# A change to a kernel

A Trainium2 kernel in raw Bass. Each change is traced through the code before it is run; then its result is given, and at the end why.

## The inputs

From the reference program:

~~~python
kernel_name = 'mk_cond_resid_d4_seqx_r8_704b70'
~~~

The reference program's inputs, by name, type and shape:

~~~text
x: float32 [8, 128, 512]
itok_B_0_7: int32 [8]
itok_B_0_2: int32 [8]
itok_Bx16_0_63: int32 [8, 16]
itok_B_207_1644: int32 [8]
itok_B_0_23: int32 [8]
L0_cond_W: float32 [512, 512]
L0_cond_Wr: float32 [8, 512]
L0_cond_A: float32 [8, 16, 512]
L0_cond_B: float32 [8, 512, 16]
L1_cond_W: float32 [512, 512]
L1_cond_lora_A: float32 [5, 512, 32]
L1_cond_lora_B_w: float32 [512, 32]
L2_cond_Wq: float32 [4096, 512]
L2_cond_Wk: float32 [1024, 512]
L2_cond_Wv: float32 [1024, 512]
L2_cond_Wo: float32 [512, 4096]
L2_cond_q_norm_w: float32 [128]
L2_cond_k_norm_w: float32 [128]
L2_cond_k_cache: float32 [64, 32, 8, 128]
L2_cond_v_cache: float32 [64, 32, 8, 128]
L3_cond_W: float32 [512, 512]
L3_cond_b: float32 [512]
L3_cond_lora_As: float32 [32, 512, 16]
L3_cond_lora_Bs: float32 [32, 16, 512]
~~~

## The kernel

This version passes the check below. Parts that the changes do not touch are left out, as marked.

~~~python
from contextlib import ExitStack
import numpy as np
import concourse.bass as bass
from concourse import mybir
FP32 = mybir.dt.float32
FP32R = mybir.dt.float32r
BF16 = mybir.dt.bfloat16
I32 = mybir.dt.int32
U32 = mybir.dt.uint32
ALU = mybir.AluOpType
ACT = mybir.ActivationFunctionType
B, T, DM = 8, 128, 512
P = 128
KC = DM // P
E, R0 = 8, 16
R1, R3 = 32, 16
HQ, HK, D = 32, 8, 128
REP = HQ // HK
PAGES, PSIZE, NPP = 64, 32, 16
L = NPP * PSIZE
NK = L + T
KT = NK // P
N_IT = HK * B
EPS = 1e-6
LANG_BIAS, SCALING0, SCALING1, SCALING3 = 5.0, 2.0, 0.5, 2.0
MASKED = -1e30
WG = 5120
NPIECE = 8
WPIECE = WG // NPIECE
W_Q, W_KV, W_O = 0, KC * REP * D, KC * (REP * D + 2 * D)
W_BASE0, W_AR, W_BASE1, W_BASE3 = 0, KC * DM, W_O, W_O
AR = E * R0 + E
TWO_PI = 2 * np.pi
# ... lines 34 to 36 left out
ROUND = float(1.5 * 2**23)
PI_BELOW = float(np.float32(3.1415925))
def ge(eng, sem, value):
    if isinstance(value, int) and value <= 0:
        return
    eng.wait_ge(sem, value)
def wait_apart(eng, sem, value, passed):
    eng.wait_ge(sem, value)
    if not isinstance(value, int):
        eng.sem_inc(passed, 1)
def matmul3(pe, out, lhs, rhs, start, stop):
    pe.matmul(out, lhs[0], rhs[0], start=start, stop=False)
    pe.matmul(out, lhs[0], rhs[1], start=False, stop=False)
    return pe.matmul(out, lhs[1], rhs[0], start=False, stop=stop)
def f32(ap):
    return ap.bitcast(FP32)
def build(nc, x, xT, W, a1, b1, a3, b3, bcat0, bias3, kc, vc, q_w, k_w, inv_freq, ids, out):
    ctx = ExitStack()
    with ctx:
        def sb(name, shape, dt=FP32):
            return ctx.enter_context(nc.sbuf_tensor(name, shape, dt))
        def sem(name):
            return ctx.enter_context(nc.semaphore(name))
        resid = sb("resid", [P, B, DM])
        xTr = sb("xTr", [P, B, KC, T])
        WH = sb("WH", [P, 2 * WG], FP32R)
        WL = sb("WL", [P, 2 * WG], FP32R)
        Wraw = sb("Wraw", [P, WPIECE])
        ident = sb("ident", [P, P])
        tabs = sb("tabs", [P, B, 4, D])
        mask_all = sb("mask_all", [P, B, L], BF16)
        mask = sb("mask", [P, NK], BF16)
        idrow = sb("idrow", [1, 2 * B + B * NPP], I32)
        biasb = sb("biasb", [P, DM])
        neg_half = sb("neg_half", [P, 8])
        XH = sb("XH", [P, KC, T], FP32R)
        XL = sb("XL", [P, KC, T], FP32R)
        Kraw = sb("Kraw", [P, L // P, D])
        Vraw = sb("Vraw", [P, KT, D])
        VH = sb("VH", [P, KT, D], FP32R)
        VL = sb("VL", [P, KT, D], FP32R)
        KTH = sb("KTH", [P, NK], FP32R)
        KTL = sb("KTL", [P, NK], FP32R)
        QTH = sb("QTH", [P, REP * T], FP32R)
        QTL = sb("QTL", [P, REP * T], FP32R)
        rt1 = sb("rt1", [P, (REP + 1) * D])
        rt2 = sb("rt2", [P, (REP + 1) * D])
        roped = sb("roped", [P, (REP + 1) * D])
        knew = sb("knew", [P, D])
        S = sb("S", [P, REP, NK])
        PH = sb("PH", [P, 2, REP * T], FP32R)
        PL = sb("PL", [P, 2, REP * T], FP32R)
        OH = sb("OH", [P, REP * T], FP32R)
        OL = sb("OL", [P, REP * T], FP32R)
# ... lines 91 to 98 left out
        SP = [ctx.enter_context(nc.psum_tensor(f"SP{i}", [P, 1024], FP32)) for i in range(2)]
        PP = [ctx.enter_context(nc.psum_tensor(f"PP{i}", [P, 512], FP32)) for i in range(2)]
        MA = ctx.enter_context(nc.psum_tensor("MA", [P, 512], FP32))
        MB = ctx.enter_context(nc.psum_tensor("MB", [P, 512], FP32))
        def wcol(piece):
            return ((piece + NPIECE) % (2 * NPIECE)) * WPIECE
        passed = sem("passed")
        def split(eng, hi, lo, src, hi_done, count):
            eng.tensor_copy(hi, src).then_inc(hi_done, 1)
            wait_apart(eng, hi_done, count, passed)
            return eng.tensor_tensor(lo, src, f32(hi), ALU.subtract)
        setup(nc, sem, locals())
# ... lines 111 to 114 left out
def setup(nc, sem, v):
    ident, tabs, mask_all, mask, neg_half, WH, WL, Wraw = (
        v[k] for k in ("ident", "tabs", "mask_all", "mask", "neg_half", "WH", "WL", "Wraw"))
    ang, turns, red = (v["S"][:, i, 0:B * D // 2].rearrange("p (b f) -> p b f", b=B) for i in range(3))
    cosv = v["S"][:, 3, 0:B * D // 2].rearrange("p (b f) -> p b f", b=B)
    sinv = v["rt2"][:, 0:B * D // 2].rearrange("p (b f) -> p b f", b=B)
    redc = v["roped"][:, 0:B * D // 2].rearrange("p (b f) -> p b f", b=B)
    keyno = v["rt1"][:, 0:L]
    invf = v["knew"][:, 0:D // 2]
    qw, kw = v["rt1"][:, 512:640], v["Kraw"][:, 0, :]
    seqi = v["Kraw"][:, 1, 0:B].bitcast(I32)
    seqf, pos, tokno = (v["Kraw"][:, 2, 16 * i:16 * i + B] for i in range(3))
    loaded, w_loaded, const, w_high, w_low, step, sin_done, cos_done, tok_in = (
        sem(f"setup_{n}") for n in ("loaded", "w_loaded", "const", "w_high", "w_low", "step", "sin", "cos", "tok"))
    ids = v["ids"]
    n_ids = 2 * B + B * NPP
    with nc.Block() as block:
        @block.sync
        def _(sp):
            for i in range(NPIECE):
                if i:
                    sp.wait_ge(w_low, i)
                sp.dma_start(Wraw[:, :], v["W"][0, :, i * WPIECE:(i + 1) * WPIECE]).then_inc(w_loaded, 16)
            sp.wait_ge(w_loaded, 16 * NPIECE)
        @block.scalar
        def _(act):
            for dst, src in (
                (seqi, ids[n_ids:n_ids + B].partition_broadcast(P)),
                (invf, v["inv_freq"].partition_broadcast(P)),
                (qw, v["q_w"].partition_broadcast(P)),
                (kw, v["k_w"].partition_broadcast(P)),
                (v["xTr"][:, :, :, :], v["xT"]),
                (v["resid"][:, :, :], v["x"].rearrange("b t d -> t b d")),
                (v["biasb"][:, :], v["bias3"].partition_broadcast(P)),
                (v["idrow"][:, :], ids[0:n_ids].rearrange("(a n) -> a n", a=1)),
            ):
                act.dma_start(dst, src).then_inc(loaded, 16)
            act.wait_ge(step, 8)
            act.activation(sinv, red, ACT.Sin).then_inc(sin_done, 1)
            act.wait_ge(step, 12)
            act.activation(cosv, redc, ACT.Sin).then_inc(cos_done, 1)
            act.wait_ge(loaded, 16 * 8)
        @block.gpsimd
        def _(pool):
            pool.iota(keyno, pattern=[[1, L]], base=0, channel_multiplier=0,
                      allow_small_or_imprecise_dtypes=True).then_inc(const, 1)
            pool.iota(tokno[:, 0:1], pattern=[[0, 1]], base=0, channel_multiplier=1,
                      allow_small_or_imprecise_dtypes=True).then_inc(const, 1)
            pool.memset(ident[:, :], 0.0).then_inc(tok_in, 1)
            wait_apart(pool, tok_in, 1, v["passed"])
            pool.affine_select(out=ident[:, :], in_=ident[:, :], compare_op=ALU.not_equal, fill=1.0, base=0,
                               pattern=[[-1, P]], channel_multiplier=1)
            pool.memset(neg_half[:, :], -0.5)
            pool.memset(mask[:, :], 0.0)
            for i in range(NPIECE):
                wait_apart(pool, w_loaded, 16 * (i + 1), v["passed"])
                c = v["wcol"](i)
                v["split"](pool, WH[:, c:c + WPIECE], WL[:, c:c + WPIECE], Wraw[:, :], w_high, i + 1).then_inc(w_low, 1)
        @block.vector
        def _(dve):
            count = [0]
            def done(ins):
                count[0] += 1
                ins.then_inc(step, 1)
                dve.wait_ge(step, count[0])
            half = [P, B, D // 2]
            dve.wait_ge(loaded, 16 * 8)
            dve.wait_ge(const, 2)
            done(dve.tensor_copy(seqf, seqi))
            done(dve.tensor_scalar(pos, seqf, tokno[:, 0:1], None, ALU.add))
            done(dve.tensor_tensor(ang, pos.unsqueeze(2).broadcast_to(half), invf.unsqueeze(1).broadcast_to(half),
                                   ALU.mult))
            done(dve.tensor_scalar(turns, ang, float(1 / TWO_PI), ROUND, ALU.mult, ALU.add))
            done(dve.tensor_scalar(turns, turns, ROUND, None, ALU.subtract))
            done(dve.scalar_tensor_tensor(out=red, in0=turns, scalar=-C1, in1=ang, op0=ALU.mult, op1=ALU.add))
            done(dve.scalar_tensor_tensor(out=ang, in0=turns, scalar=-C2, in1=red, op0=ALU.mult, op1=ALU.add))
            done(dve.scalar_tensor_tensor(out=red, in0=turns, scalar=-C3, in1=ang, op0=ALU.mult, op1=ALU.add))
            done(dve.tensor_scalar(redc, red, float(np.pi / 2), None, ALU.add))
            done(dve.tensor_scalar(turns, redc, PI_BELOW, -TWO_PI, ALU.is_gt, ALU.mult))
            done(dve.tensor_tensor(redc, redc, turns, ALU.add))
            done(dve.tensor_scalar(redc, redc, PI_BELOW, -PI_BELOW, ALU.min, ALU.max))
            dve.wait_ge(sin_done, 1)
            dve.wait_ge(cos_done, 1)
            full = [P, B, 2, D // 2]
            for n, (trig, w) in enumerate(((cosv, qw), (sinv, qw), (cosv, kw), (sinv, kw))):
                dve.tensor_tensor(tabs[:, :, n, :].rearrange("p b (a f) -> p b a f", a=2),
                                  trig.unsqueeze(2).broadcast_to(full),
                                  w.rearrange("p (a f) -> p a f", a=2).unsqueeze(1).broadcast_to(full), ALU.mult)
            for b in range(B):
                dve.tensor_scalar(mask_all[:, b, :], keyno, seqf[:, b:b + 1], MASKED, ALU.is_ge, ALU.mult)
def layer0(nc, sem, v):
    resid, xTr, XH, XL, WH, WL, Wraw, ident = (v[k] for k in ("resid", "xTr", "XH", "XL", "WH", "WL", "Wraw", "ident"))
    SP, PP, MA, MB = v["SP"], v["PP"], v["MA"], v["MB"]
    NH = E * R0
    h_all = v["S"][:, :, :].rearrange("p a b -> p (a b)")[:, 0:B * NH].rearrange("p (b n) -> p b n", b=B)
# ... lines 210 to 212 left out
        small[:, 64 * i:64 * i + B * E].rearrange("p (b e) -> p b e", b=B) for i in range(6))
    topi = v["roped"][:, 0:B * E].bitcast(U32).rearrange("p (b e) -> p b e", b=B)
    lang_i = v["roped"][:, 64:64 + B].bitcast(I32)
    lang, diff, ediff, esum, w0, w1 = (v["roped"][:, 128 + 16 * i:128 + 16 * i + B] for i in range(6))
    hg = v["knew"]
    BH, BL = v["PH"][:, 0, :], v["PL"][:, 0, :]
    Braw = v["Kraw"][:, :, :].rearrange("p a b -> p (a b)")
    HH, HL = v["OH"][:, 0:NH], v["OL"][:, 0:NH]
    names = ("x_high", "x_split", "w_loaded", "w_high", "w_low", "base_done", "read", "loaded", "b_high", "b_split",
             "enum", "step", "exp", "gated", "hT", "hT_high", "hT_split", "lora_done", "added")
    (x_high, x_split, w_loaded, w_high, w_low, base_done, read, loaded, b_high, b_split,
     enum_done, step, exp_done, gated, hT_done, hT_high, hT_split, lora_done, added) = (sem(f"l0_{n}") for n in names)
    n_ids = 2 * B + B * NPP
    w = WG
    with nc.Block() as block:
        @block.sync
        def _(sp):
            sp.dma_start(lang_i, v["ids"][n_ids + B:n_ids + 2 * B].partition_broadcast(P)).then_inc(loaded, 16)
            sp.dma_start(Braw, v["bcat0"]).then_inc(loaded, 16)
            for i in range(NPIECE):
                if i:
                    sp.wait_ge(w_low, i)
                sp.dma_start(Wraw[:, :], v["W"][1, :, i * WPIECE:(i + 1) * WPIECE]).then_inc(w_loaded, 16)
            sp.wait_ge(loaded, 32)
        @block.gpsimd
        def _(pool):
            pool.iota(enum, pattern=[[0, B], [1, E]], base=0, channel_multiplier=0,
                      allow_small_or_imprecise_dtypes=True).then_inc(enum_done, 1)
            wait_apart(pool, loaded, 32, v["passed"])
            v["split"](pool, BH, BL, Braw, b_high, 1).then_inc(b_split, 1)
            with pool.Fori(0, B) as b:
                wait_apart(pool, base_done, b, v["passed"])
                v["split"](pool, XH[:, :, :], XL[:, :, :], xTr[:, bass.ds(b, 1), :, :], x_high, b + 1)\
                    .then_inc(x_split, 1)
                wait_apart(pool, w_loaded, 16 * b + 16, v["passed"])
                v["split"](pool, WH[:, bass.ds(b * WPIECE, WPIECE)], WL[:, bass.ds(b * WPIECE, WPIECE)], Wraw[:, :],
                           w_high, b + 1).then_inc(w_low, 1)
        @block.tensor
        def _(pe):
            with pe.Fori(0, B) as b:
                pe.wait_ge(x_split, b + 1)
                pe.wait_ge(read, 2 * b)
                for c in range(KC):
                    base = w + W_BASE0 + c * DM
                    matmul3(pe, SP[0][:, 0:DM], (XH[:, c, :], XL[:, c, :]), (WH[:, base:base + DM], WL[:, base:base + DM]),
                            c == 0, c == KC - 1)
                for c in range(KC):
                    ar = w + W_AR + c * AR
                    last = matmul3(pe, SP[1][:, 0:AR], (XH[:, c, :], XL[:, c, :]), (WH[:, ar:ar + AR], WL[:, ar:ar + AR]),
                                   c == 0, c == KC - 1)
                last.then_inc(base_done, 1)
            pe.wait_ge(b_split, 1)
            with pe.Fori(0, B) as b:
                pe.wait_ge(gated, b + 1)
                pe.transpose(PP[0][:, 0:P], hg[:, :], ident[:, :]).then_inc(hT_done, 1)
                pe.wait_ge(hT_split, b + 1)
                pe.wait_ge(added, b)
                matmul3(pe, SP[0][:, 0:DM], (HH, HL), (BH, BL), True, True).then_inc(lora_done, 1)
        @block.scalar
        def _(act):
            act.wait_ge(step, 5)
            act.activation(ediff, diff, ACT.Exp).then_inc(exp_done, 1)
            with act.Fori(0, B) as b:
                act.wait_ge(hT_done, b + 1)
                act.activation(HH, PP[0][:, 0:P], ACT.Copy).then_inc(hT_high, 1)
        @block.vector
        def _(dve):
            with dve.Fori(0, B) as b:
                dve.wait_ge(base_done, b + 1)
                row = resid[:, bass.ds(b, 1), :].rearrange("p a d -> p (a d)")
                dve.tensor_tensor(row, SP[0][:, 0:DM], row, ALU.add).then_inc(read, 1)
                hl = h_all[:, bass.ds(b, 1), :].rearrange("p a d -> p (a d)")
                dve.tensor_copy(hl, SP[1][:, 0:NH])
                dve.tensor_copy(logits[:, bass.ds(b, 1), :].rearrange("p a d -> p (a d)"), SP[1][:, NH:AR])\
                    .then_inc(read, 1)
            dve.wait_ge(read, 2 * B)
            dve.wait_ge(loaded, 32)
            dve.wait_ge(enum_done, 1)
            count = [0]
            def done(ins):
                count[0] += 1
                ins.then_inc(step, 1)
                dve.wait_ge(step, count[0])
            all8 = [P, B, E]
            done(dve.tensor_copy(lang, lang_i))
            done(dve.tensor_tensor(onehot, enum, lang.unsqueeze(2).broadcast_to(all8), ALU.is_equal))
            done(dve.scalar_tensor_tensor(out=logits, in0=onehot, scalar=LANG_BIAS, in1=logits, op0=ALU.mult,
                                          op1=ALU.add))
            for b in range(B):
                ins = dve.max(top[:, b, :], logits[:, b, :])
            done(ins)
            done(dve.tensor_tensor(diff, top[:, :, 1], top[:, :, 0], ALU.subtract))
            for b in range(B):
                ins = dve.max_index(topi[:, b, :], top[:, b, :], logits[:, b, :])
            done(ins)
            dve.tensor_copy(idf, topi)
            dve.wait_ge(exp_done, 1)
            done(dve.tensor_scalar(esum, ediff, 1.0, None, ALU.add))
            done(dve.reciprocal(w0, esum))
            done(dve.tensor_tensor(w1, w0, ediff, ALU.mult))
            dve.tensor_tensor(gates, enum, idf[:, :, 0:1].broadcast_to(all8), ALU.is_equal)
            done(dve.tensor_tensor(g2, enum, idf[:, :, 1:2].broadcast_to(all8), ALU.is_equal))
            done(dve.tensor_tensor(gates, gates, w0.unsqueeze(2).broadcast_to(all8), ALU.mult))
            done(dve.tensor_tensor(g2, g2, w1.unsqueeze(2).broadcast_to(all8), ALU.mult))
            done(dve.tensor_tensor(gates, gates, g2, ALU.add))
            done(dve.tensor_scalar(gates, gates, SCALING0, None, ALU.mult))
            with dve.Fori(0, B) as b:
                dve.wait_ge(hT_done, b)
                dve.tensor_tensor(hg[:, :].rearrange("p (e r) -> p e r", e=E),
                                  h_all[:, bass.ds(b, 1), :].rearrange("p a (e r) -> p (a e) r", e=E),
                                  gates[:, bass.ds(b, 1), :].rearrange("p a e -> p (a e)").unsqueeze(2)
                                  .broadcast_to([P, E, R0]), ALU.mult).then_inc(gated, 1)
                dve.wait_ge(hT_high, b + 1)
                dve.tensor_tensor(HL, PP[0][:, 0:P], f32(HH), ALU.subtract).then_inc(hT_split, 1)
                dve.wait_ge(lora_done, b + 1)
                row = resid[:, bass.ds(b, 1), :].rearrange("p a d -> p (a d)")
                dve.tensor_tensor(row, SP[0][:, 0:DM], row, ALU.add).then_inc(added, 1)
def lora_layer(nc, sem, v, name, a_rows, rank, b_of, id_at, scaling, wbase, out):
    resid, xTr, XH, XL, WH, WL, ident = (v[k] for k in ("resid", "xTr", "XH", "XL", "WH", "WL", "ident"))
    SP, PP, MA, MB = v["SP"], v["PP"], v["MA"], v["MB"]
    Araw = v["Kraw"]
    Braw = v["Vraw"][:, 0:KC, :].rearrange("p a b -> p (a b)")
    AH, AL = (v[k][:, :].rearrange("p (c r) -> p c r", c=KC) for k in ("QTH", "QTL"))
    BH, BL = v["PH"][:, 0, :], v["PL"][:, 0, :]
    xs, xo, y = v["S"][:, 0, 0:DM], v["S"][:, 1, 0:DM], v["S"][:, 2, 0:DM]
    LH, LL = v["OH"][:, 0:T], v["OL"][:, 0:T]
    names = ("zero", "loaded", "ab_high", "ab_split", "x_copied", "x_biased", "xT", "xT_high", "xT_split", "low",
             "low_high", "low_split", "base", "y", "yT", "kept", "stored")
# ... lines 341 to 343 left out
    def row(b):
        return resid[:, bass.ds(b, 1), :].rearrange("p a d -> p (a d)")
    with nc.Block() as block:
        @block.sync
        def _(sp):
            sp.wait_ge(zeroed, 2)
            with sp.Fori(0, B) as b:
                wait_apart(sp, ab_split, 2 * b, v["passed"])
                a = sp.value_load(v["idrow"][0:1, bass.ds(b + id_at, 1)], min_val=0, max_val=a_rows.shape[0] - 1)
                sp.dma_start(Araw[:, :, 0:rank],
                             a_rows[bass.ds(a, 1), :, :, :].rearrange("a p c r -> p (a c) r")).then_inc(loaded, 16)
                if last_layer:
                    src = v["b3"][bass.ds(a, 1), :, :].rearrange("a r n -> (a r) n")
                else:
                    src = v["b1"]
                sp.dma_start(Braw[0:rank, :], src).then_inc(loaded, 16)
                if last_layer:
                    sp.wait_ge(y_done, b + 1)
                    sp.dma_start(out[bass.ds(b, 1), :, :].rearrange("a t d -> (a t) d"), y).then_inc(stored, 16)
            if last_layer:
                sp.wait_ge(stored, 16 * B)
        @block.gpsimd
        def _(pool):
            pool.memset(Araw[:, :, :], 0.0).then_inc(zeroed, 1)
            pool.memset(Braw, 0.0).then_inc(zeroed, 1)
            with pool.Fori(0, B) as b:
                wait_apart(pool, loaded, 32 * b + 32, v["passed"])
                wait_apart(pool, base_done, b, v["passed"])
                v["split"](pool, AH, AL, Araw[:, :, :], ab_high, 2 * b + 1).then_inc(ab_split, 1)
                v["split"](pool, BH, BL, Braw, ab_high, 2 * b + 2).then_inc(ab_split, 1)
                if not last_layer:
                    wait_apart(pool, y_done, b + 1, v["passed"])
                    pool.tensor_copy(row(b), y).then_inc(kept, 1)
        @block.scalar
        def _(act):
            with act.Fori(0, B) as b:
                act.wait_ge(y_done, b)
                act.wait_ge(xT_done, b)
                act.activation(xs, row(b), ACT.Copy).then_inc(x_copied, 1)
                act.wait_ge(xT_done, b + 1)
                act.wait_ge(base_done, b)
                act.activation(XH[:, :, :].rearrange("p c t -> p (c t)"), MA[:, :], ACT.Copy).then_inc(xT_high, 1)
                act.wait_ge(low_done, b + 1)
                act.activation(LH, MB[:, 0:T], ACT.Copy, scale=scaling).then_inc(low_high, 1)
                if not last_layer:
                    act.wait_ge(yT_done, b + 1)
                    act.activation(xTr[:, bass.ds(b, 1), :, :].rearrange("p a c t -> p (a c t)"), PP[0][:, :],
                                   ACT.Copy).then_inc(kept, 1)
        @block.vector
        def _(dve):
            with dve.Fori(0, B) as b:
                if last_layer:
                    ge(dve, y_done, b)
                    dve.tensor_tensor(xo, row(b), v["biasb"][:, :], ALU.add).then_inc(x_biased, 1)
                dve.wait_ge(xT_high, b + 1)
                dve.tensor_tensor(XL[:, :, :].rearrange("p c t -> p (c t)"), MA[:, :],
                                  f32(XH[:, :, :]).rearrange("p c t -> p (c t)"), ALU.subtract).then_inc(xT_split, 1)
                dve.wait_ge(low_high, b + 1)
                dve.scalar_tensor_tensor(out=LL, in0=MB[:, 0:T], scalar=scaling, in1=f32(LH), op0=ALU.mult,
                                         op1=ALU.subtract).then_inc(low_split, 1)
                dve.wait_ge(base_done, b + 1)
                if last_layer:
                    dve.wait_ge(x_biased, b + 1)
                    dve.wait_ge(stored, 16 * b)
                    dve.tensor_tensor(y, SP[0][:, 0:DM], xo, ALU.add).then_inc(y_done, 1)
                else:
                    dve.wait_ge(kept, 2 * b)
                    dve.wait_ge(x_copied, b + 1)
                    dve.tensor_tensor(y, SP[0][:, 0:DM], xs, ALU.add).then_inc(y_done, 1)
        @block.tensor
        def _(pe):
            with pe.Fori(0, B) as b:
                pe.wait_ge(x_copied, b + 1)
                for c in range(KC):
                    last = pe.transpose(MA[:, c * T:(c + 1) * T], xs[:, c * P:(c + 1) * P], ident[:, :])
                last.then_inc(xT_done, 1)
                pe.wait_ge(xT_split, b + 1)
                pe.wait_ge(ab_split, 2 * b + 2)
                for c in range(KC):
                    last = matmul3(pe, MB[:, 0:T], (AH[:, c, :], AL[:, c, :]), (XH[:, c, :], XL[:, c, :]), c == 0,
                                   c == KC - 1)
                last.then_inc(low_done, 1)
                pe.wait_ge(y_done, b)
                for c in range(KC):
                    at = wbase + c * DM
                    matmul3(pe, SP[0][:, 0:DM], (XH[:, c, :], XL[:, c, :]), (WH[:, at:at + DM], WL[:, at:at + DM]), c == 0,
                            False)
                pe.wait_ge(low_split, b + 1)
                matmul3(pe, SP[0][:, 0:DM], (LH, LL), (BH, BL), False, True).then_inc(base_done, 1)
                if not last_layer:
                    pe.wait_ge(y_done, b + 1)
                    pe.wait_ge(kept, 2 * b)
                    for c in range(KC):
                        last = pe.transpose(PP[0][:, c * T:(c + 1) * T], y[:, c * P:(c + 1) * P], ident[:, :])
                    last.then_inc(yT_done, 1)
def attention(nc, sem, v):
    (resid, xTr, XH, XL, WH, WL, Wraw, ident, tabs, mask_all, mask, Kraw, Vraw, VH, VL, KTH, KTL, QTH, QTL, rt1, rt2,
     roped, knew, S, PH, PL, OH, OL, squares, ssq, var, rstd, mx, nbias, rsum, rinv, SP, PP, MA, MB, idrow,
     neg_half) = (v[k] for k in (
         "resid xTr XH XL WH WL Wraw ident tabs mask_all mask Kraw Vraw VH VL KTH KTL QTH QTL rt1 rt2 "
         "roped knew S PH PL OH OL squares ssq var rstd mx nbias rsum rinv SP PP MA MB idrow neg_half").split())
    kc, vc, W = v["kc"], v["vc"], v["W"]
    names = ("k_loaded v_loaded mask_loaded w_loaded w_high w_split x_high x_split v_high v_split q_proj kv_proj "
             "kT kT_high kT_split q_stats q_mults q_roped q_var q_rstd kv_read k_mults k_roped k_var k_rstd k_ready "
             "qT qT_high qT_split knT knT_high knT_split scores masked nbias exps rinv probs pT p_high p_split pv "
             "o_high o_split o_proj o_added").split()
    s = dict(zip(names, (sem(f"a_{n}") for n in names)))
    (k_loaded, v_loaded, mask_loaded, w_loaded, w_high, w_split, x_high, x_split, v_high, v_split, q_proj, kv_proj,
     kT_done, kT_high, kT_split, q_stats, q_mults, q_roped, q_var, q_rstd, kv_read, k_mults, k_roped, k_var, k_rstd,
     k_ready, qT_done, qT_high, qT_split, knT_done, knT_high, knT_split, scored, masked, nbias_done, exp_done,
     rinv_done, probs, pT_done, p_high, p_split, pv_done, o_high, o_split, o_proj, o_added) = (s[n] for n in names)
    QW = REP * D
    AHEAD = NPIECE + 1
    def batch_row(b):
        return resid[:, bass.ds(b, 1), :].rearrange("p a d -> p (a d)")
    with nc.Block() as block:
        @block.sync
        def _(sp):
            def load_pages(j, raw, cache, loaded):
                for n in range(NPP):
                    page = sp.value_load(idrow[0:1, bass.ds(2 * B + (j % B) * NPP + n, 1)], min_val=0,
                                         max_val=PAGES - 1)
                    q = n % 4
                    sp.dma_start(raw[PSIZE * q:PSIZE * (q + 1), n // 4, :],
                                 cache[bass.ds((j // B) * PAGES + page, 1), :, :].rearrange("a k d -> (a k) d"))\
                        .then_inc(loaded, 16)
            def load_piece(i):
                p = i + NPIECE
                sp.dma_start(Wraw[:, :], W[bass.ds(p // NPIECE, 1), :, bass.ds((p % NPIECE) * WPIECE, WPIECE)]
                             .rearrange("g p n -> p (g n)")).then_inc(w_loaded, 16)
            def load_mask(j):
                sp.dma_start(mask[:, 0:L], mask_all[:, bass.ds(j % B, 1), :].rearrange("p a n -> p (a n)"))\
                    .then_inc(mask_loaded, 16)
            def loads(i):
                wait_apart(sp, kT_done, i + 1, v["passed"])
                load_pages(i + 1, Kraw, kc, k_loaded)
                ge(sp, w_split, i + 1)
                load_piece(i + AHEAD)
                wait_apart(sp, v_split, i + 1, v["passed"])
                load_pages(i + 1, Vraw, vc, v_loaded)
                ge(sp, masked, REP * i + REP)
                load_mask(i + 1)
            load_pages(0, Kraw, kc, k_loaded)
            load_piece(NPIECE)
            load_pages(0, Vraw, vc, v_loaded)
            load_mask(0)
            with sp.Fori(0, N_IT - 1) as i:
                loads(i)
        @block.gpsimd
        def _(pool):
            def split_x(j):
                wait_apart(pool, kv_proj, j, v["passed"]) if not isinstance(j, int) or j else None
                v["split"](pool, XH[:, :, :], XL[:, :, :], xTr[:, bass.ds(j % B, 1), :, :], x_high, j + 1)\
                    .then_inc(x_split, 1)
            def split_piece(i, count):
                wait_apart(pool, w_loaded, 16 * count, v["passed"])
                c = ((i + 2 * NPIECE) % (2 * NPIECE)) * WPIECE
                v["split"](pool, WH[:, bass.ds(c, WPIECE)], WL[:, bass.ds(c, WPIECE)], Wraw[:, :], w_high, count)\
                    .then_inc(w_split, 1)
            def step(i, last=False):
                wait_apart(pool, v_loaded, 16 * NPP * (i + 1), v["passed"])
                wait_apart(pool, kv_read, i + 1, v["passed"])
                wait_apart(pool, pv_done, KT * i, v["passed"]) if not isinstance(i, int) or i else None
                v["split"](pool, VH[:, :, :], VL[:, :, :], Vraw[:, :, :], v_high, i + 1).then_inc(v_split, 1)
                if not last:
                    ge(pool, o_proj, i - 1)
                    split_piece(i + AHEAD, i + 2)
                for h in range(REP):
                    wait_apart(pool, rinv_done, REP * i + h + 1, v["passed"])
                    pool.tensor_scalar(S[:, h, :], S[:, h, :], rinv[:, h:h + 1], 1.0, ALU.mult, ALU.mult)\
                        .then_inc(probs, 1)
                if not last:
                    norms(i + 1)
                    split_x(i + 2)
            def norms(j):
                wait_apart(pool, q_var, j + 1, v["passed"])
                pool.tensor_tensor(rstd[:, 0:REP], var[:, 0:REP], neg_half[:, 0:REP], ALU.pow).then_inc(q_rstd, 1)
                wait_apart(pool, k_var, j + 1, v["passed"])
                pool.tensor_tensor(rstd[:, REP:REP + 1], var[:, REP:REP + 1], neg_half[:, 0:1], ALU.pow)\
                    .then_inc(k_rstd, 1)
            split_x(0)
            split_piece(NPIECE, 1)
            norms(0)
            split_x(1)
            step(0)
            with pool.Fori(1, N_IT - 1) as i:
                step(i)
            step(N_IT - 1, last=True)
        @block.scalar
        def _(act):
            def q_squares(j):
                act.wait_ge(q_mults, j + 1)
                for h in range(REP):
                    last = act.activation(squares[:, h * D:(h + 1) * D], MA[:, h * D:(h + 1) * D], ACT.Square,
                                          accum_out=ssq[:, h:h + 1])
                last.then_inc(q_stats, 1)
            def kv(j):
                act.wait_ge(k_mults, j + 1)
                ge(act, v_split, j)
                act.activation(Vraw[:, KT - 1, :], MA[:, D:2 * D], ACT.Copy)
                act.activation(squares[:, QW:QW + D], MA[:, 0:D], ACT.Square, accum_out=ssq[:, REP:REP + 1])\
                    .then_inc(kv_read, 1)
            def kT(j):
                act.wait_ge(kT_done, j + 1)
                ge(act, scored, REP * j)
                act.activation(KTH[:, 0:L], MB[:, :], ACT.Copy).then_inc(kT_high, 1)
            def qT(j):
                act.wait_ge(qT_done, j + 1)
                act.activation(QTH[:, :], MB[:, :], ACT.Copy).then_inc(qT_high, 1)
            def knT(j):
                act.wait_ge(knT_done, j + 1)
                act.activation(KTH[:, L:NK], PP[1][:, 0:T], ACT.Copy).then_inc(knT_high, 1)
            def exp(i, h):
                act.wait_ge(nbias_done, REP * i + h + 1)
                act.activation(S[:, h, :], S[:, h, :], ACT.Exp, bias=nbias[:, h:h + 1], scale=rstd[:, h:h + 1],
                               accum_out=rsum[:, h:h + 1]).then_inc(exp_done, 1)
            def pT(i, t):
                act.wait_ge(pT_done, KT * i + t + 1)
                ge(act, pv_done, KT * i + t - 1)
                act.activation(PH[:, t % 2, :], PP[t % 2][:, :], ACT.Copy).then_inc(p_high, 1)
            def o(i):
                act.wait_ge(pv_done, KT * i + KT)
                ge(act, o_proj, i)
                act.activation(OH[:, :], MA[:, :], ACT.Copy).then_inc(o_high, 1)
            def step(i, last=False):
                exp(i, 0)
                exp(i, 1)
                if not last:
                    q_squares(i + 1)
                exp(i, 2)
                exp(i, 3)
                if not last:
                    kv(i + 1)
                    kT(i + 1)
                for t in range(KT):
                    pT(i, t)
                if not last:
                    qT(i + 1)
                    knT(i + 1)
                o(i)
            q_squares(0)
            kv(0)
            kT(0)
            qT(0)
            knT(0)
            step(0)
            with act.Fori(1, N_IT - 1) as i:
                step(i)
            step(N_IT - 1, last=True)
        @block.vector
        def _(dve):
            def rope(j, at, n, src, table, read, summed):
# ... lines 596 to 598 left out
                H = D // 2
# ... lines 600 to 624 left out
            def kT(j):
                dve.wait_ge(kT_high, j + 1)
                dve.tensor_tensor(KTL[:, 0:L], MB[:, :], f32(KTH[:, 0:L]), ALU.subtract).then_inc(kT_split, 1)
# ... lines 628 to 699 left out
        def _(pe):
            def w_half(j):
                return ((j // B) % 2) * WG
# ... lines 703 to 705 left out
            def q_project(j):
                pe.wait_ge(x_split, j + 1)
                if not isinstance(j, int) or j:
                    ge(pe, w_split, j)
                ge(pe, o_split, j - 1)
                for c in range(KC):
                    last = matmul3(pe, MA[:, :], (XH[:, c, :], XL[:, c, :]), weights(j, W_Q + c * QW, QW), c == 0,
                                   c == KC - 1)
                last.then_inc(q_proj, 1)
            def kv_project(j):
                pe.wait_ge(q_stats, j + 1)
                pe.wait_ge(q_mults, j + 1)
                for c in range(KC):
                    last = matmul3(pe, MA[:, 0:2 * D], (XH[:, c, :], XL[:, c, :]), weights(j, W_KV + c * 2 * D, 2 * D),
                                   c == 0, c == KC - 1)
                last.then_inc(kv_proj, 1)
            def k_transpose(j):
                pe.wait_ge(k_loaded, 16 * NPP * (j + 1))
                ge(pe, o_added, j - 1)
                if isinstance(j, int) and j == 1:
                    pe.wait_ge(qT_split, 1)
                for t in range(L // P):
                    last = pe.transpose(MB[:, t * P:(t + 1) * P], Kraw[:, t, :], ident[:, :])
                last.then_inc(kT_done, 1)
            def q_transpose(j):
                pe.wait_ge(q_roped, j + 1)
                pe.wait_ge(kT_split, j + 1)
                for h in range(REP):
                    last = pe.transpose(MB[:, h * T:(h + 1) * T], roped[:, h * D:(h + 1) * D], ident[:, :])
                last.then_inc(qT_done, 1)
            def kn_transpose(j):
                pe.wait_ge(k_ready, j + 1)
                ge(pe, p_split, KT * (j - 1) + 4)
                pe.transpose(PP[1][:, 0:T], knew[:, :], ident[:, :]).then_inc(knT_done, 1)
            def score(i, h):
                if h == 0:
# ... lines 742 to 746 left out
                matmul3(pe, SP[h % 2][:, 0:L], qs, (KTH[:, 0:L], KTL[:, 0:L]), True, True)
                matmul3(pe, SP[h % 2][:, L:NK], qs, (KTH[:, L:NK], KTL[:, L:NK]), True, True).then_inc(scored, 1)
            def p_transpose(i, t):
                if t == 0:
# ... lines 751 to 757 left out
            def pv(i, t, last_step=False):
                pe.wait_ge(p_split, KT * i + t + 1)
                if t == 0:
                    pe.wait_ge(v_split, i + 1)
                    if not last_step:
                        pe.wait_ge(kv_read, i + 2)
# ... lines 764 to 766 left out
                matmul3(pe, MA[:, :], (VH[:, t, :], VL[:, t, :]), (PH[:, t % 2, :], PL[:, t % 2, :]), t == 0,
                        t == KT - 1).then_inc(pv_done, 1)
            def o_project(i):
                pe.wait_ge(o_split, i + 1)
# ... lines 771 to 805 left out
def kernel(**inputs):
# ... lines 807 to 809 left out
    def chunks(w):
        return w.T.reshape(-1, P, w.shape[0]).transpose(1, 0, 2)
    f = np.float32
    W = np.zeros((HK + 2, P, WG), f)
# ... lines 814 to 819 left out
        rows = slice(g * REP * D, (g + 1) * REP * D)
        kv = np.concatenate([a["L2_cond_Wk"][g * D:(g + 1) * D], a["L2_cond_Wv"][g * D:(g + 1) * D]], 0)
# ... lines 822 to 825 left out
    arrays = {
# ... lines 827 to 829 left out
        "a1": np.ascontiguousarray(a["L1_cond_lora_A"].reshape(-1, KC, P, R1).transpose(0, 2, 1, 3)),
        "b1": np.ascontiguousarray(a["L1_cond_lora_B_w"].T),
        "a3": np.ascontiguousarray(a["L3_cond_lora_As"].reshape(-1, KC, P, R3).transpose(0, 2, 1, 3)),
        "b3": np.ascontiguousarray(a["L3_cond_lora_Bs"]),
        "bcat0": np.ascontiguousarray(a["L0_cond_B"].transpose(0, 2, 1).reshape(E * R0, DM)),
        "bias3": np.ascontiguousarray(a["L3_cond_b"]),
        "kc": np.ascontiguousarray(a["L2_cond_k_cache"].transpose(2, 0, 1, 3)).reshape(HK * PAGES, PSIZE, D),
        "vc": np.ascontiguousarray(a["L2_cond_v_cache"].transpose(2, 0, 1, 3)).reshape(HK * PAGES, PSIZE, D),
        "q_w": np.ascontiguousarray(a["L2_cond_q_norm_w"]),
        "k_w": np.ascontiguousarray(a["L2_cond_k_norm_w"]),
        "inv_freq": f(1) / half_pow,
        "ids": np.concatenate([a["itok_B_0_2"], a["itok_B_0_23"], a["itok_Bx16_0_63"].reshape(-1),
                               a["itok_B_207_1644"], a["itok_B_0_7"]]),
    }
    nc = bacc.Bacc("TRN2", target_bir_lowering=False, num_devices=1)
    args = {k: nc.dram_tensor(f"in_{k}", x.shape, mybir.dt.from_np(x.dtype), kind="ExternalInput").ap()
            for k, x in arrays.items()}
    out = nc.dram_tensor("out_0", (B, T, DM), FP32, kind="ExternalOutput").ap()
    build(nc, out=out, **args)
# ... lines 849 to 851 left out
~~~

## The check

Each version is built for the chip and then run in the instruction-level simulator with its race detector on. The run must end, and the outputs must be finite and agree with the reference within bounds. A version can fail by a data race, a semaphore race, a deadlock, NaN or inf, wrong values, a read of memory that it has not written, or a refusal by the build. The simulator fills memory that was never written with NaN and refuses most reads of bytes that still belong to an earlier tile.

## Change 1, to the kernel above

~~~diff
--- before.py
+++ after.py
@@ -20,6 +20,7 @@
 L = NPP * PSIZE
 NK = L + T
 KT = NK // P
+KCT = L // P
 N_IT = HK * B
 EPS = 1e-6
 LANG_BIAS, SCALING0, SCALING1, SCALING3 = 5.0, 2.0, 0.5, 2.0
@@ -50,7 +51,7 @@
     return pe.matmul(out, lhs[1], rhs[0], start=False, stop=stop)
 def f32(ap):
     return ap.bitcast(FP32)
-def build(nc, x, xT, W, a1, b1, a3, b3, bcat0, bias3, kc, vc, q_w, k_w, inv_freq, ids, out):
+def build(nc, x, xT, W, a1, b1, a3, b3, bcat0, bias3, kv_cache, table, q_w, k_w, inv_freq, ids, out):
     ctx = ExitStack()
     with ctx:
         def sb(name, shape, dt=FP32):
@@ -66,13 +67,14 @@
         tabs = sb("tabs", [P, B, 4, D])
         mask_all = sb("mask_all", [P, B, L], BF16)
         mask = sb("mask", [P, NK], BF16)
-        idrow = sb("idrow", [1, 2 * B + B * NPP], I32)
+        idrow = sb("idrow", [1, 2 * B], I32)
+        key_rows = sb("key_rows", [P, N_IT * KCT], U32)
+        rows = sb("rows", [P, KCT], U32)
         biasb = sb("biasb", [P, DM])
         neg_half = sb("neg_half", [P, 8])
         XH = sb("XH", [P, KC, T], FP32R)
         XL = sb("XL", [P, KC, T], FP32R)
-        Kraw = sb("Kraw", [P, L // P, D])
-        Vraw = sb("Vraw", [P, KT, D])
+        KV = sb("KV", [P, KT, 2 * D])
         VH = sb("VH", [P, KT, D], FP32R)
         VL = sb("VL", [P, KT, D], FP32R)
         KTH = sb("KTH", [P, NK], FP32R)
@@ -121,21 +123,27 @@
     redc = v["roped"][:, 0:B * D // 2].rearrange("p (b f) -> p b f", b=B)
     keyno = v["rt1"][:, 0:L]
     invf = v["knew"][:, 0:D // 2]
-    qw, kw = v["rt1"][:, 512:640], v["Kraw"][:, 0, :]
-    seqi = v["Kraw"][:, 1, 0:B].bitcast(I32)
-    seqf, pos, tokno = (v["Kraw"][:, 2, 16 * i:16 * i + B] for i in range(3))
-    loaded, w_loaded, const, w_high, w_low, step, sin_done, cos_done, tok_in = (
-        sem(f"setup_{n}") for n in ("loaded", "w_loaded", "const", "w_high", "w_low", "step", "sin", "cos", "tok"))
+    qw, kw = v["rt1"][:, 512:640], v["KV"][:, 0, 0:D]
+    seqi = v["KV"][:, 1, 0:B].bitcast(I32)
+    seqf, pos, tokno, key_in_page = (v["KV"][:, 2, 16 * i:16 * i + B] for i in range(4))
+    pages_i = v["KV"][:, 3, 0:B * KCT].bitcast(I32)
+    pages, first_rows = (v["KV"][:, 4, 32 * i:32 * i + B * KCT] for i in range(2))
+    loaded, w_loaded, const, w_high, w_low, step, sin_done, cos_done, tok_in, pages_in = (
+        sem(f"setup_{n}") for n in ("loaded", "w_loaded", "const", "w_high", "w_low", "step", "sin", "cos", "tok", "pages"))
     ids = v["ids"]
-    n_ids = 2 * B + B * NPP
+    n_ids = 2 * B
     with nc.Block() as block:
         @block.sync
         def _(sp):
+            for q in range(P // PSIZE):
+                sp.dma_start(pages_i[q * PSIZE:(q + 1) * PSIZE, :], v["table"][q, :].partition_broadcast(PSIZE))\
+                    .then_inc(pages_in, 16)
             for i in range(NPIECE):
                 if i:
                     sp.wait_ge(w_low, i)
                 sp.dma_start(Wraw[:, :], v["W"][0, :, i * WPIECE:(i + 1) * WPIECE]).then_inc(w_loaded, 16)
             sp.wait_ge(w_loaded, 16 * NPIECE)
+            sp.wait_ge(pages_in, 16 * P // PSIZE)
         @block.scalar
         def _(act):
             for dst, src in (
@@ -160,6 +168,11 @@
                       allow_small_or_imprecise_dtypes=True).then_inc(const, 1)
             pool.iota(tokno[:, 0:1], pattern=[[0, 1]], base=0, channel_multiplier=1,
                       allow_small_or_imprecise_dtypes=True).then_inc(const, 1)
+            for q in range(P // PSIZE):
+                pool.wait_ge(const, 2 + q)
+                pool.iota(key_in_page[q * PSIZE:(q + 1) * PSIZE, 0:1], pattern=[[0, 1]], base=0, channel_multiplier=1,
+                          allow_small_or_imprecise_dtypes=True).then_inc(const, 1)
+            pool.wait_ge(const, 2 + P // PSIZE)
             pool.memset(ident[:, :], 0.0).then_inc(tok_in, 1)
             wait_apart(pool, tok_in, 1, v["passed"])
             pool.affine_select(out=ident[:, :], in_=ident[:, :], compare_op=ALU.not_equal, fill=1.0, base=0,
@@ -179,7 +192,7 @@
                 dve.wait_ge(step, count[0])
             half = [P, B, D // 2]
             dve.wait_ge(loaded, 16 * 8)
-            dve.wait_ge(const, 2)
+            dve.wait_ge(const, 2 + P // PSIZE)
             done(dve.tensor_copy(seqf, seqi))
             done(dve.tensor_scalar(pos, seqf, tokno[:, 0:1], None, ALU.add))
             done(dve.tensor_tensor(ang, pos.unsqueeze(2).broadcast_to(half), invf.unsqueeze(1).broadcast_to(half),
@@ -200,6 +213,12 @@
                 dve.tensor_tensor(tabs[:, :, n, :].rearrange("p b (a f) -> p b a f", a=2),
                                   trig.unsqueeze(2).broadcast_to(full),
                                   w.rearrange("p (a f) -> p a f", a=2).unsqueeze(1).broadcast_to(full), ALU.mult)
+            dve.wait_ge(pages_in, 16 * P // PSIZE)
+            done(dve.tensor_copy(pages, pages_i))
+            done(dve.tensor_scalar(first_rows, pages, float(PSIZE), key_in_page[:, 0:1], ALU.mult, ALU.add))
+            for g in range(HK):
+                dve.tensor_scalar(v["key_rows"][:, g * B * KCT:(g + 1) * B * KCT], first_rows,
+                                  float(g * PAGES * PSIZE), None, ALU.add)
             for b in range(B):
                 dve.tensor_scalar(mask_all[:, b, :], keyno, seqf[:, b:b + 1], MASKED, ALU.is_ge, ALU.mult)
 def layer0(nc, sem, v):
@@ -216,13 +235,13 @@
     lang, diff, ediff, esum, w0, w1 = (v["roped"][:, 128 + 16 * i:128 + 16 * i + B] for i in range(6))
     hg = v["knew"]
     BH, BL = v["PH"][:, 0, :], v["PL"][:, 0, :]
-    Braw = v["Kraw"][:, :, :].rearrange("p a b -> p (a b)")
+    Braw = v["KV"][:, :, :].rearrange("p a b -> p (a b)")[:, 0:DM]
     HH, HL = v["OH"][:, 0:NH], v["OL"][:, 0:NH]
     names = ("x_high", "x_split", "w_loaded", "w_high", "w_low", "base_done", "read", "loaded", "b_high", "b_split",
              "enum", "step", "exp", "gated", "hT", "hT_high", "hT_split", "lora_done", "added")
     (x_high, x_split, w_loaded, w_high, w_low, base_done, read, loaded, b_high, b_split,
      enum_done, step, exp_done, gated, hT_done, hT_high, hT_split, lora_done, added) = (sem(f"l0_{n}") for n in names)
-    n_ids = 2 * B + B * NPP
+    n_ids = 2 * B
     w = WG
     with nc.Block() as block:
         @block.sync
@@ -330,8 +349,9 @@
 def lora_layer(nc, sem, v, name, a_rows, rank, b_of, id_at, scaling, wbase, out):
     resid, xTr, XH, XL, WH, WL, ident = (v[k] for k in ("resid", "xTr", "XH", "XL", "WH", "WL", "ident"))
     SP, PP, MA, MB = v["SP"], v["PP"], v["MA"], v["MB"]
-    Araw = v["Kraw"]
-    Braw = v["Vraw"][:, 0:KC, :].rearrange("p a b -> p (a b)")
+    kv = v["KV"][:, :, :].rearrange("p a b -> p (a b)")
+    Araw = kv[:, 0:KC * P].rearrange("p (c r) -> p c r", c=KC)
+    Braw = kv[:, KC * P:KC * P + DM]
     AH, AL = (v[k][:, :].rearrange("p (c r) -> p c r", c=KC) for k in ("QTH", "QTL"))
     BH, BL = v["PH"][:, 0, :], v["PL"][:, 0, :]
     xs, xo, y = v["S"][:, 0, 0:DM], v["S"][:, 1, 0:DM], v["S"][:, 2, 0:DM]
@@ -437,18 +457,18 @@
                         last = pe.transpose(PP[0][:, c * T:(c + 1) * T], y[:, c * P:(c + 1) * P], ident[:, :])
                     last.then_inc(yT_done, 1)
 def attention(nc, sem, v):
-    (resid, xTr, XH, XL, WH, WL, Wraw, ident, tabs, mask_all, mask, Kraw, Vraw, VH, VL, KTH, KTL, QTH, QTL, rt1, rt2,
+    (resid, xTr, XH, XL, WH, WL, Wraw, ident, tabs, mask_all, mask, KV, key_rows, rows, VH, VL, KTH, KTL, QTH, QTL, rt1, rt2,
      roped, knew, S, PH, PL, OH, OL, squares, ssq, var, rstd, mx, nbias, rsum, rinv, SP, PP, MA, MB, idrow,
      neg_half) = (v[k] for k in (
-         "resid xTr XH XL WH WL Wraw ident tabs mask_all mask Kraw Vraw VH VL KTH KTL QTH QTL rt1 rt2 "
+         "resid xTr XH XL WH WL Wraw ident tabs mask_all mask KV key_rows rows VH VL KTH KTL QTH QTL rt1 rt2 "
          "roped knew S PH PL OH OL squares ssq var rstd mx nbias rsum rinv SP PP MA MB idrow neg_half").split())
-    kc, vc, W = v["kc"], v["vc"], v["W"]
-    names = ("k_loaded v_loaded mask_loaded w_loaded w_high w_split x_high x_split v_high v_split q_proj kv_proj "
+    kv_cache, W = v["kv_cache"], v["W"]
+    names = ("rows_copied kv_loaded mask_loaded w_loaded w_high w_split x_high x_split v_high v_split q_proj kv_proj "
              "kT kT_high kT_split q_stats q_mults q_roped q_var q_rstd kv_read k_mults k_roped k_var k_rstd k_ready "
              "qT qT_high qT_split knT knT_high knT_split scores masked nbias exps rinv probs pT p_high p_split pv "
              "o_high o_split o_proj o_added").split()
     s = dict(zip(names, (sem(f"a_{n}") for n in names)))
-    (k_loaded, v_loaded, mask_loaded, w_loaded, w_high, w_split, x_high, x_split, v_high, v_split, q_proj, kv_proj,
+    (rows_copied, kv_loaded, mask_loaded, w_loaded, w_high, w_split, x_high, x_split, v_high, v_split, q_proj, kv_proj,
      kT_done, kT_high, kT_split, q_stats, q_mults, q_roped, q_var, q_rstd, kv_read, k_mults, k_roped, k_var, k_rstd,
      k_ready, qT_done, qT_high, qT_split, knT_done, knT_high, knT_split, scored, masked, nbias_done, exp_done,
      rinv_done, probs, pT_done, p_high, p_split, pv_done, o_high, o_split, o_proj, o_added) = (s[n] for n in names)
@@ -459,14 +479,6 @@
     with nc.Block() as block:
         @block.sync
         def _(sp):
-            def load_pages(j, raw, cache, loaded):
-                for n in range(NPP):
-                    page = sp.value_load(idrow[0:1, bass.ds(2 * B + (j % B) * NPP + n, 1)], min_val=0,
-                                         max_val=PAGES - 1)
-                    q = n % 4
-                    sp.dma_start(raw[PSIZE * q:PSIZE * (q + 1), n // 4, :],
-                                 cache[bass.ds((j // B) * PAGES + page, 1), :, :].rearrange("a k d -> (a k) d"))\
-                        .then_inc(loaded, 16)
             def load_piece(i):
                 p = i + NPIECE
                 sp.dma_start(Wraw[:, :], W[bass.ds(p // NPIECE, 1), :, bass.ds((p % NPIECE) * WPIECE, WPIECE)]
@@ -475,17 +487,11 @@
                 sp.dma_start(mask[:, 0:L], mask_all[:, bass.ds(j % B, 1), :].rearrange("p a n -> p (a n)"))\
                     .then_inc(mask_loaded, 16)
             def loads(i):
-                wait_apart(sp, kT_done, i + 1, v["passed"])
-                load_pages(i + 1, Kraw, kc, k_loaded)
                 ge(sp, w_split, i + 1)
                 load_piece(i + AHEAD)
-                wait_apart(sp, v_split, i + 1, v["passed"])
-                load_pages(i + 1, Vraw, vc, v_loaded)
                 ge(sp, masked, REP * i + REP)
                 load_mask(i + 1)
-            load_pages(0, Kraw, kc, k_loaded)
             load_piece(NPIECE)
-            load_pages(0, Vraw, vc, v_loaded)
             load_mask(0)
             with sp.Fori(0, N_IT - 1) as i:
                 loads(i)
@@ -495,16 +501,28 @@
                 wait_apart(pool, kv_proj, j, v["passed"]) if not isinstance(j, int) or j else None
                 v["split"](pool, XH[:, :, :], XL[:, :, :], xTr[:, bass.ds(j % B, 1), :, :], x_high, j + 1)\
                     .then_inc(x_split, 1)
+            def gather(j):
+                pool.tensor_copy(rows[:, :], key_rows[:, bass.ds(j * KCT, KCT)]).then_inc(rows_copied, 1)
+                wait_apart(pool, rows_copied, j + 1, v["passed"])
+                for t in range(KCT):
+                    pool.indirect_dma_start(KV[:, t, :], None, kv_cache,
+                                            bass.IndirectOffsetOnAxis(ap=rows[:, t:t + 1], axis=0))\
+                        .then_inc(kv_loaded, 16)
             def split_piece(i, count):
                 wait_apart(pool, w_loaded, 16 * count, v["passed"])
                 c = ((i + 2 * NPIECE) % (2 * NPIECE)) * WPIECE
                 v["split"](pool, WH[:, bass.ds(c, WPIECE)], WL[:, bass.ds(c, WPIECE)], Wraw[:, :], w_high, count)\
                     .then_inc(w_split, 1)
             def step(i, last=False):
-                wait_apart(pool, v_loaded, 16 * NPP * (i + 1), v["passed"])
+                wait_apart(pool, kv_loaded, 16 * KCT * (i + 1), v["passed"])
                 wait_apart(pool, kv_read, i + 1, v["passed"])
-                wait_apart(pool, pv_done, KT * i, v["passed"]) if not isinstance(i, int) or i else None
-                v["split"](pool, VH[:, :, :], VL[:, :, :], Vraw[:, :, :], v_high, i + 1).then_inc(v_split, 1)
+                if not isinstance(i, int) or i:
+                    wait_apart(pool, pv_done, KT * i, v["passed"])
+                v["split"](pool, VH[:, :, :], VL[:, :, :], KV[:, :, D:2 * D], v_high, i + 1).then_inc(v_split, 1)
+                if not last:
+                    wait_apart(pool, kT_done, i + 1, v["passed"])
+                    wait_apart(pool, v_split, i + 1, v["passed"])
+                    gather(i + 1)
                 if not last:
                     ge(pool, o_proj, i - 1)
                     split_piece(i + AHEAD, i + 2)
@@ -521,6 +539,7 @@
                 wait_apart(pool, k_var, j + 1, v["passed"])
                 pool.tensor_tensor(rstd[:, REP:REP + 1], var[:, REP:REP + 1], neg_half[:, 0:1], ALU.pow)\
                     .then_inc(k_rstd, 1)
+            gather(0)
             split_x(0)
             split_piece(NPIECE, 1)
             norms(0)
@@ -540,7 +559,7 @@
             def kv(j):
                 act.wait_ge(k_mults, j + 1)
                 ge(act, v_split, j)
-                act.activation(Vraw[:, KT - 1, :], MA[:, D:2 * D], ACT.Copy)
+                act.activation(KV[:, KT - 1, D:2 * D], MA[:, D:2 * D], ACT.Copy)
                 act.activation(squares[:, QW:QW + D], MA[:, 0:D], ACT.Square, accum_out=ssq[:, REP:REP + 1])\
                     .then_inc(kv_read, 1)
             def kT(j):
@@ -720,12 +739,12 @@
                                    c == 0, c == KC - 1)
                 last.then_inc(kv_proj, 1)
             def k_transpose(j):
-                pe.wait_ge(k_loaded, 16 * NPP * (j + 1))
+                pe.wait_ge(kv_loaded, 16 * KCT * (j + 1))
                 ge(pe, o_added, j - 1)
                 if isinstance(j, int) and j == 1:
                     pe.wait_ge(qT_split, 1)
                 for t in range(L // P):
-                    last = pe.transpose(MB[:, t * P:(t + 1) * P], Kraw[:, t, :], ident[:, :])
+                    last = pe.transpose(MB[:, t * P:(t + 1) * P], KV[:, t, 0:D], ident[:, :])
                 last.then_inc(kT_done, 1)
             def q_transpose(j):
                 pe.wait_ge(q_roped, j + 1)
@@ -833,12 +852,14 @@
         "b3": np.ascontiguousarray(a["L3_cond_lora_Bs"]),
         "bcat0": np.ascontiguousarray(a["L0_cond_B"].transpose(0, 2, 1).reshape(E * R0, DM)),
         "bias3": np.ascontiguousarray(a["L3_cond_b"]),
-        "kc": np.ascontiguousarray(a["L2_cond_k_cache"].transpose(2, 0, 1, 3)).reshape(HK * PAGES, PSIZE, D),
-        "vc": np.ascontiguousarray(a["L2_cond_v_cache"].transpose(2, 0, 1, 3)).reshape(HK * PAGES, PSIZE, D),
+        "kv_cache": np.concatenate([a["L2_cond_k_cache"], a["L2_cond_v_cache"]], -1).transpose(2, 0, 1, 3)
+        .reshape(HK * PAGES * PSIZE, 2 * D),
+        "table": np.ascontiguousarray(a["itok_Bx16_0_63"].reshape(B, KCT, P // PSIZE).transpose(2, 0, 1))
+        .reshape(P // PSIZE, B * KCT),
         "q_w": np.ascontiguousarray(a["L2_cond_q_norm_w"]),
         "k_w": np.ascontiguousarray(a["L2_cond_k_norm_w"]),
         "inv_freq": f(1) / half_pow,
-        "ids": np.concatenate([a["itok_B_0_2"], a["itok_B_0_23"], a["itok_Bx16_0_63"].reshape(-1),
+        "ids": np.concatenate([a["itok_B_0_2"], a["itok_B_0_23"],
                                a["itok_B_207_1644"], a["itok_B_0_7"]]),
     }
     nc = bacc.Bacc("TRN2", target_bir_lowering=False, num_devices=1)
~~~

### Trace

1. The diff, in order.
 - `KCT = L // P` = 4. `build` takes `kv_cache` and `table` for `kc` and `vc`.
 - Buffers: `idrow` shrinks to [1, 16]; `key_rows` [P, 256] U32 and `rows` [P, 4] U32 are new; `KV` [P, 5, 256] replaces `Kraw` and `Vraw`.
 - Setup: scratch moves into KV slots 0 to 4; semaphore `pages_in`; four table DMAs on SP; four Pool iotas counted on `const`; Vector builds `key_rows`.
 - layer0: `Braw` becomes KV flat 0:512; `n_ids` = 16.
 - lora_layer: `Araw` is KV flat 0:512, `Braw` 512:1024.
 - attention: `load_pages` leaves SP; `gather` on Pool; `rows_copied` and `kv_loaded` replace `k_loaded` and `v_loaded`; the V split, ACT's V write and PE's K transposes use KV.
 - Host: merged cache, `table`, shorter `ids`.

2. Space. KV takes 5120 bytes against 2048 + 2560, `key_rows` 1024, `rows` 16, and `idrow` gives back 512. Net growth is 1040 bytes. The printed buffers sum to about 200 KB before, and the small ones at lines 91 to 98 are left out. The Trainium skill (SBUF) gives about 208 KiB usable, 212,992 bytes, so the visible part leaves over 11 KB before those omitted buffers.

3. Setup scratch: does anything overlap inside KV? Slot 0 0:128 is `kw`; slot 1 0:8 `seqi`; slot 2 holds 0:8, 16:24, 32:40 and 48:56; slot 3 0:32 `pages_i`; slot 4 0:32 `pages` and 32:64 `first_rows`. All are disjoint, and none is reused by another queue during the block.

4. `const`. Two iotas raise it to 2; `pool.wait_ge(const, 2 + q)` then precedes each of four more, ending at 6. All increments come from Pool. Vector moved from 2 to `dve.wait_ge(const, 2 + P // PSIZE)` = 6, so `tokno` and `key_in_page` are both complete. Could the old value 2 have remained anywhere? No other printed wait on `const` exists.

5. `pages_in`. Four DMAs of +16 and waits at 16 * 128 // 32 = 64, the full total, so partial completions cannot satisfy it. Vector waits before `tensor_copy(pages, pages_i)`. The four partition slices 0:32 to 96:128 cover all of `pages_i`.

6. `step`. Two new `done` calls raise it from 12 to 14. Could they meet ACT's waits at 8 and 12 wrongly? They come after Vector has waited for `sin_done` and `cos_done`, by which time ACT has passed both waits. `first_rows` is waited for before the eight `key_rows` writes. Those have no wait of their own, but their reader is Pool in the later attention block, after the ends of the blocks between, the same boundary that publishes `tabs`.

7. Index arithmetic. `table[q, b*4 + t]` is page 4t + q of batch b, from `reshape(B, KCT, 4).transpose(2, 0, 1)`. Partition 32q + r, column t receives key 128t + 32q + r, matching the removed `q = n % 4` and `n // 4`. Row = page * 32 + r + g * 2048, at most 16383; the cache has 8 * 64 * 32 = 16384 rows. Values are small integers, exact in fp32. The column for iteration j is `j * KCT`: j = 0 gives 0:4, j = 9 (g=1, b=1) gives 36:40 = 32 + 4, j = 63 gives 252:256.
 Does an iota on partitions 32:64 count r from 0? The arithmetic needs the channel count relative to the slice. The Trainium skill does not say; writing four slices with base 0 only makes sense under that reading, so a residual doubt stays.

8. `ids`. Now B, B, seq, lang. `n_ids` = 16 selects seq at 16:24 and lang at 24:32; `idrow` takes 0:16, the two adapter id lists. Both definitions of `n_ids` changed together. The page columns of `idrow` were read only by the removed `load_pages` among printed lines.

9. layer0 and lora_layer. KV flattened has 1280 columns; 0:512 and 512:1024 are disjoint. Both LoRA halves are memset, and SP waits `zeroed` at 2 before loading. Widths equal the old ones.

10. Operands of the gather. Output `KV[:, t, :]` is [128, 256], source rows are 256 wide, offsets are `rows[:, t:t+1]`, one per partition. The DMA is issued from GpSimd, where the Trainium skill (DMA) places indirect transfers. It is a same-dtype copy into SBUF, with no PSUM.

11. Can `rows` be rewritten under a DMA still reading it? `gather(i+1)` runs in step i after `wait_apart(pool, kv_loaded, 16 * KCT * (i + 1), ...)`. At i = 0 that is 64, all four DMAs of gather(0); at i = 30, 1984; at i = 62, 4032. The previous gather has therefore landed entirely. Before the DMAs, `rows_copied` is awaited at j + 1: 1, 2, then i + 2 in the loop, equal to the copies made. The copy-to-DMA dependence is closed.

12. KV reuse. Gather(i+1) writes slots 0 to 3. Readers of K for i are PE transposes, closed by `kT_done, i + 1`. Readers of V for i are both split instructions. The final subtract increments `v_split`, and its input copy was awaited through `v_high`; the wait at i + 1 closes them. ACT writes slot 4, D:2D only, which the gather never touches. `ge(act, v_split, j)` protects that slot, and `kv_read, i + 1` precedes the split that reads it. Slot 4's K half is not read by the printed attention code.

13. Consumers. PE waits `kv_loaded` at 64(j + 1), while gather j + 1 cannot start until `kT_done` reaches j + 1, so a later gather cannot fill the count. Four DMAs share the semaphore, but each waiter wants the entire group, which respects the DMA page's warning.

14. Does the later K load create a cycle? PE's k_transpose(i+1) awaits gather(i+1), which follows Pool waits for `kv_read` i+1, `pv_done` 5i and `kT_done` i+1. k_transpose(i+1) already waits `o_added` at i, so the output addition of step i-1, hence its projection and pv, precede it. Those Pool waits need no later PE work. For i = 0, gather(0) stands before split_x(0), and step 0's gather needs only first-iteration K and V. It precedes the probs loop, and ACT's exps of that step are not held by it. The full PE order is left out, but this printed wait bounds it.

15. SP now does only weight and mask loads; `w_split` and `masked` still guard their buffers, and the waits removed guarded only removed loads. After the last step no gather remains in flight, since step 63 waits for 4096; the following LoRA memset of KV is safe.

16. Weighing. No fault is found. The riskiest new access is the gather into KV with the reused `rows`; `kv_loaded` at the top of step, with `kT_done` and `v_split`, closes it. The sliced iota remains a small doubt toward wrong values. The forecast is a pass.

Verdict before the run: it passes the check (chance of passing: 84 in 100).

### Result

The version passed the check.

## Why change 1 passed

A near version failed with a data race:

~~~text
RaceCondition: Serialization hazard (Pool instruction with Q7 core 2 writing SBUF partitions 32-47 then Pool instruction with Q7 core 0 writing SBUF partitions 32-47): the earlier instruction is Pool instruction #7 and engine Pool is only synchronized with Pool instructions through #4 when the current instruction issues; two Q7 cores both reading, or both writing, the same 16 SBUF partitions at the same time can corrupt data and hang the Pool engine (seen on trn2 hardware). Make the Pool engine wait for the earlier instruction's completion before it issues the current one.
Earlier instruction:
[cut]
~~~

From that version to this one:

~~~diff
--- before.py
+++ after.py
@@ -170,6 +170,8 @@
                       allow_small_or_imprecise_dtypes=True).then_inc(const, 1)
             for q in range(P // PSIZE):
+                pool.wait_ge(const, 2 + q)
                 pool.iota(key_in_page[q * PSIZE:(q + 1) * PSIZE, 0:1], pattern=[[0, 1]], base=0, channel_multiplier=1,
                           allow_small_or_imprecise_dtypes=True).then_inc(const, 1)
+            pool.wait_ge(const, 2 + P // PSIZE)
             pool.memset(ident[:, :], 0.0).then_inc(tok_in, 1)
             wait_apart(pool, tok_in, 1, v["passed"])
~~~

The change adds four `iota`s into `key_in_page[q * PSIZE:(q + 1) * PSIZE, 0:1]`, whose start partitions are 0, 32, 64 and 96. Q7 cores are counted from the operand's start. At q = 1, core 0 writes partitions 32-47; in the full-height `iota`s of `keyno` and `tokno`, core 2 writes them.

The near version lacked only `pool.wait_ge(const, 2 + q)` and `pool.wait_ge(const, 2 + P // PSIZE)`. Its message names core 2, then core 0, writing partitions 32-47. That fits a full-height `iota`, likely `tokno`, against the q = 1 slice; the pair is cut. Different columns do not help, since the message's rule is about the same 16 partitions: two cores both reading or both writing them must be separated by a wait for completion. The Trainium skill's GPSIMD page warns that consecutive Pool instructions are no barrier between cores, in terms of stale reads; this both-writing rule comes from the message.

Here the q = 0 wait at 2 covers `keyno` and `tokno` before any slice. The final wait at 6 covers all four slices before `pool.memset(ident[:, :], 0.0)`, where core 2 again serves 32-47, core 4 serves 64-79 and core 6 serves 96-111. Removing just one of the waits was not run.

On a chip. No chip run of this version is shown, and a pass in the simulator leaves that open.

The trace in hindsight. The forecast was right. The pass rests on the Pool waits, which step 4 quoted in part but read only as semaphore counting for Vector; the hazard between Q7 cores was never tested. Step 4 is false in "No other printed wait on `const` exists": `pool.wait_ge(const, 2 + P // PSIZE)`, a wait at 6, stands before the `ident` memset. The other numbers recount correctly, among them net growth of 1040 bytes, `step` at 14, last row 16383 and the final `kv_loaded` wait at 4096. The pass settles for the simulator step 7's doubt that a sliced `iota` counts from 0. Step 14 rested partly on PE order in left-out lines, and step 2 on omitted small buffers; both held in the build and run.

To carry over. When Pool instructions with different start partitions are added beside full-height ones, map each operand's Q7 cores from its own start and check for a completion wait, before and after, wherever two cores write the same 16 partitions.
